# Transformer block: layer normalisation, windowed attention, top-2 mixture of experts

A Trainium2 kernel in raw Bass, and a series of changes to it. Each change is traced through the code, then its result is given.

The kernel runs three stages, norm_project, attend and experts, each a block in which five engines follow their own instruction streams and meet through semaphores, most of which begin at START. norm_project normalises the tokens, computes queries, keys, values and router logits as split high and low parts, and stores the queries and keys to DRAM. attend goes through 8 batches of 16 heads: the sync engine loads stacks of heads, the tensor engine forms scores, transposes and weighted values in PSUM banks, the scalar and vector engines compute and split the weights, and gpsimd places the values and adds the bias to xb. The output projection of each batch but the last runs during the next batch and shares bank_m with the transposes of the softmax inverses. The top-2 routing table is built during attention, the weights of all experts but the last are loaded into g.pool meanwhile, and the experts stage then gathers rows by that table.

## The inputs

The reference program's inputs, by name, type and shape:

~~~text
L0_attn_x: float32 [8, 512, 256]
L0_attn_Wqkv: float32 [256, 768]
L0_attn_bqkv: float32 [768]
L0_attn_Wout: float32 [256, 256]
L0_attn_bout: float32 [256]
L0_ffn_router_w: float32 [256, 8]
L0_ffn_router_b: float32 [8]
L0_ffn_w1: float32 [8, 256, 1024]
L0_ffn_b1: float32 [8, 1024]
L0_ffn_w2: float32 [8, 1024, 256]
L0_ffn_b2: float32 [8, 256]
~~~

## The kernel

This version passes the check below. Parts that the changes do not touch are left out, as marked.

~~~python
import math
from contextlib import ExitStack
import concourse.bass as bass
from concourse import mybir
from concourse.alu_op_type import AluOpType as ALU
F32 = mybir.dt.float32
F32R = mybir.dt.float32r
I32 = mybir.dt.int32
U32 = mybir.dt.uint32
ACT = mybir.ActivationFunctionType
AX = mybir.AxisListType.X
P = 128
B, N, D = 8, 512, 256
T = B * N
H, DH = 16, 16
HALF = 64
E, F = 8, 1024
DC = D // P
FC = F // P
TB = N // P
NT = T // P
HC = P // DH
ROWS = 2 * P
STEPS = (2 * T + E * (ROWS - 1)) // ROWS
RING = 3
assert STEPS % RING == 0
SLOTS = STEPS * ROWS
HT = SLOTS // P
EPS = 1e-5
GP = 2
GROUPS = H // (2 * GP)
STACK = 12 * 16
WIDE = 3 * D + 2 * E
QW = N + HALF
SENT = -(-2 * NT // (B - 2))
LAST_SENT = 2 * NT - SENT * (B - 3)
QK_SPLIT = 4 * 2 * DC * N
SCALE = -DH ** -0.5
FAR = 3.0e38
# ... lines 40 to 46 left out
START = 1
def start(eng, sems):
    for sem in sems:
        eng.sem_inc(sem, START)
# ... lines 51 to 63 left out
def norm_project(nc, g):
    with ExitStack() as ctx:
        def sb(name, shape, dt=F32):
            return ctx.enter_context(nc.sbuf_tensor(name, shape, dt))
        by = {"sp": [], "pool": [], "v": [], "act": [], "pe": []}
        def sem(name, engine):
            by[engine].append(ctx.enter_context(nc.semaphore(name)))
            return by[engine][-1]
        ps = ctx.enter_context(nc.psum_tensor("ps_project", [P, 8, 512], F32))
# ... lines 73 to 107 left out
        s_tr = sem("s_tr", "pe")
        s_hi = sem("s_hi", "act")
        s_lo = sem("s_lo", "v")
        s_lglo = sem("s_lglo", "v")
        s_lgout = sem("s_lgout", "v")
        s_qk = sem("s_qk", "pe")
        s_qkhi = sem("s_qkhi", "act")
        s_bq = sem("s_bq", "act")
        s_qklo = sem("s_qklo", "v")
        s_qkstore = [sem("s_qkstore0", "sp"), sem("s_qkstore1", "sp")]
        s_v = sem("s_v", "pe")
        s_vhi = sem("s_vhi", "act")
        s_vlo = sem("s_vlo", "v")
        bank_t, bank_qk, bank_v = (0, 1), (2, 3), 4
        qk_hi = g.pool[:, 0:2 * 2 * DC * N].rearrange("p (r m n) -> p r m n", r=2, m=2 * DC)
        qk_lo = g.pool[:, 2 * 2 * DC * N:4 * 2 * DC * N].rearrange("p (r m n) -> p r m n", r=2, m=2 * DC)
        x_rows = g.x.rearrange("b (t p) d -> b p t d", p=P)
        xn_rows = g.xn_dram.rearrange("(b t p) d -> b p t d", t=TB, p=P)
        QK0 = START + 1
        def more(b, ahead):
            return not isinstance(b, int) or b + ahead < B
        def each_batch(eng, batch):
            with eng.Fori(0, B // 2 - 1) as pair:
                for par in range(2):
                    batch(2 * pair + par, par)
            for par in range(2):
                batch(B - 2 + par, par)
        def v_tiles(n):
            return ps[:, bank_v + 2 * n:bank_v + 2 * n + 2, 0:D].rearrange("p t (c d) -> p t c d", c=DC)
        with nc.Block() as block:
            @block.sync
            def _(sp):
                start(sp, by["sp"])
                start(sp, g.s_stack)
                def load(b, par):
                    sp.dma_start(x[:, par], x_rows[ds(b, 1)].rearrange("b p t d -> (b p) t d")
                                 ).then_inc(s_x, 16)
                load(0, 0)
                sp.dma_start(w_raw[:], g.Wqkv.rearrange("(c p) n -> p c n", p=P)).then_inc(s_w, 16)
                sp.dma_start(rw_raw[:], g.router_w.rearrange("(c p) e -> p c e", p=P)).then_inc(s_w, 16)
                sp.dma_start(rb[:], g.router_b.partition_broadcast(P)).then_inc(s_w, 16)
                sp.dma_start(b_qk[:], g.bqk_cols).then_inc(s_w, 16)
                sp.wait_ge(s_x, 16 + START)
                load(1, 1)
                def store_xn(b, par):
                    sp.dma_start(xn_rows[ds(b, 1)].rearrange("b p t d -> (b p) t d"),
                                 xn[:, par]).then_inc(s_xnout, 16)
                sp.wait_ge(s_xn, 1 + START)
# ... lines 156 to 158 left out
                def batch(b, par):
                    for half in range(2):
                        m = slice(half * DC, (half + 1) * DC)
                        sp.wait_ge(s_qklo, 4 * b + DC * half + DC + QK0)
                        sp.sem_inc(g.tick, 1)
                        for split, of in ((g.hi_dram, qk_hi), (g.lo_dram, qk_lo)):
                            sp.dma_start(split[ds(b, 1), m].rearrange("b m p n -> (b p) m n"),
                                         of[:, par, m]).then_inc(s_qkstore[par], 16)
                        if half == 0 and more(b, 1):
                            sp.wait_ge(s_xn, b + 2 + START)
                            sp.sem_inc(g.tick, 1)
                            if more(b, 3):
                                sp.wait_ge(s_x, 16 * b + 48 + START)
                                sp.sem_inc(g.tick, 1)
                                load(b + 3, 1 - par)
                            sp.wait_ge(s_xnout, 16 * b + 16 + START)
                            sp.sem_inc(g.tick, 1)
                            store_xn(b + 1, 1 - par)
# ... lines 177 to 179 left out
                for par in range(2):
                    sp.wait_ge(s_qkstore[par], 32 * (B - 4) + START)
                sp.wait_ge(s_zero, 3 + START)
                sp.dma_start(g.table_dram.rearrange("(p h) w -> p h w", p=P), g.plain.bitcast(F32)
                             ).then_inc(s_table, 16)
                batch(B - 4, 0)
                load_stack(sp, g, 0, 0)
                batch(B - 3, 1)
                load_stack(sp, g, 0, 1)
                batch(B - 2, 0)
                batch(B - 1, 1)
                sp.wait_ge(s_table, 16 + START)
                sp.wait_ge(s_xnout, 16 * B + START)
                for par in range(2):
                    sp.wait_ge(s_qkstore[par], 32 * B + START)
            @block.gpsimd
            def _(pool):
                start(pool, by["pool"])
                pool.memset(g.ident[:], 0.0).then_inc(s_ident, 1)
                pool.wait_ge(s_ident, 1 + START)
                pool.affine_select(out=g.ident[:], in_=g.ident[:], compare_op=ALU.not_equal, fill=1.0,
                                   base=0, pattern=[[-1, P]], channel_multiplier=1).then_inc(s_ident, 1)
                pool.memset(g.q_st[:].bitcast(F32), 0.0).then_inc(s_zero, 1)
                pool.memset(g.k_st[:].rearrange("p r a n -> p (r a n)").bitcast(F32), 0.0).then_inc(s_zero, 1)
# ... lines 204 to 224 left out
                pool.iota(g.token, [[P, NT]], base=0, channel_multiplier=1,
                          allow_small_or_imprecise_dtypes=True).then_inc(s_const, 1)
                pool.wait_ge(s_const, 3 + START)
                pool.affine_select(out=g.band[:], in_=g.band[:], compare_op=ALU.is_ge, fill=FAR, base=2 * HALF,
# ... lines 229 to 233 left out
            def _(v):
                start(v, by["v"])
                v.sem_inc(s_qklo, 1)
                def statistics(b, ring):
# ... lines 238 to 246 left out
                    v.wait_ge(s_stats, 2 * b + 2 + START)
                    v.tensor_scalar(var[:], mv[:, :, 1], EPS, None, ALU.add).then_inc(s_var, 1)
                def inverse_root(b, fresh=False):
                    if not fresh:
# ... lines 251 to 283 left out
                def batch(b, par):
                    for m in range(2 * DC):
                        if m == DC + 1 and more(b, 1):
                            lo_of_tokens(b + 1, 1 - par)
                        v.wait_ge(s_qkhi, 4 * b + m + 1 + START)
                        v.scalar_tensor_tensor(out=qk_lo[:, par, m].bitcast(F32R), in0=ps[:, bank_qk[m % 2], :],
                                               scalar=b_s[:, m:m + 1], in1=qk_hi[:, par, m],
                                               op0=ALU.add, op1=ALU.subtract).then_inc(s_qklo, 1)
                        if m == 0 and more(b, 1):
                            inverse_root(b + 1)
                        if m == 1 and more(b, 2):
                            statistics(b + 2, par)
                        if m >= DC:
                            n = m - DC
                            v.wait_ge(s_vhi, 2 * b + n + 1 + START)
                            v.tensor_tensor(g.v_of(b, 1, 2 * n).bitcast(F32R), v_tiles(n),
                                            g.v_of(b, 0, 2 * n), ALU.subtract).then_inc(s_vlo, 1)
                    lg_ps = ps[:, bank_v:bank_v + TB, D:D + 2 * E]
                    v.tensor_tensor(lg[:], lg_ps[:, :, E:2 * E],
                                    rb[:].unsqueeze(1).to_broadcast([P, TB, E]), ALU.add
                                    ).then_inc(s_lglo, 1)
                    v.wait_ge(s_lglo, b + 1 + START)
                    v.tensor_tensor(g.logits[:, ds(b * TB, TB), :], lg_ps[:, :, 0:E], lg[:], ALU.add
                                    ).then_inc(s_lgout, 1)
# ... lines 308 to 310 left out
            def _(act):
# ... lines 312 to 315 left out
                def hi_of_tokens(b, ring):
                    for c in range(DC):
                        act.wait_ge(s_tr, 2 * b + c + 1 + START)
                        act.activation(xt_hi[:, ring, c], ps[:, bank_t[c], :], ACT.Copy).then_inc(s_hi, 1)
                def norm(b, ring, fresh=False):
                    act.wait_ge(s_rstd, b + 1 + START)
# ... lines 322 to 339 left out
                def batch(b, par):
                    for m in range(2 * DC):
                        if m == DC + 1 and more(b, 1):
                            hi_of_tokens(b + 1, 1 - par)
                        act.wait_ge(s_qk, 4 * b + m + 1 + START)
                        if m == 0:
                            act.wait_ge(s_qkstore[par], 32 * (b - par) + START)
                            act.sem_inc(g.tick, 1)
                        act.activation(qk_hi[:, par, m].bitcast(F32R), ps[:, bank_qk[m % 2], :], ACT.Identity,
                                       bias=b_s[:, m:m + 1]).then_inc(s_qkhi, 1)
                        if m == 0 and more(b, 1):
                            variance_root(b + 1)
                        if m == 1 and more(b, 1):
                            norm(b + 1, 1 - par)
                        if m >= DC:
                            n = m - DC
                            act.wait_ge(s_v, 2 * b + n + 1 + START)
                            act.activation(g.v_of(b, 0, 2 * n).bitcast(F32R), v_tiles(n), ACT.Copy).then_inc(s_vhi, 1)
# ... lines 358 to 381 left out
                def batch(b, par):
                    hi, lo = xt_hi[:, par], xt_lo[:, par]
                    pe.wait_ge(s_lo, 2 * b + 2 + START)
                    pe.sem_inc(g.tick, 1)
                    for m in range(2 * DC):
                        pe.wait_ge(s_qklo, 4 * b + m - 1 + QK0)
                        n = 0
                        for c in range(DC):
                            for w, xx in ((w_hi, hi), (w_hi, lo), (w_lo, hi)):
                                ins = pe.matmul(ps[:, bank_qk[m % 2], :], w[:, c, m * P:(m + 1) * P],
                                                xx[:, c, :], start=(n == 0), stop=(n == 5))
                                n += 1
                        ins.then_inc(s_qk, 1)
                        if m == 1:
                            pe.wait_ge(s_vlo, 2 * b + START)
                            pe.sem_inc(g.tick, 1)
                            pe.wait_ge(s_lgout, b + START)
                        if m in (1, 2):
                            values(b, hi, lo, m - 1)
                        if m == 2 and more(b, 1):
                            transpose_tokens(b + 1, 1 - par)
                    values(b, hi, lo, 2)
                    values(b, hi, lo, 3)
                each_batch(pe, batch)
def attend(nc, g):
    with ExitStack() as ctx:
        def sb(name, shape, dt=F32):
            return ctx.enter_context(nc.sbuf_tensor(name, shape, dt))
        by = {"sp": [], "pool": [], "v": [], "act": [], "pe": []}
        def sem(name, engine):
            by[engine].append(ctx.enter_context(nc.semaphore(name)))
            return by[engine][-1]
        W = 2 * P
        SPAN = 3 * W + P
        WT = 4
        ps = ctx.enter_context(nc.psum_tensor("ps_attend", [P, 8, 512], F32))
# ... lines 418 to 490 left out
        s_sent = ctx.enter_context(nc.semaphore("s_sent"))
# ... lines 492 to 495 left out
        def at_tile(i):
            return slice(W * i, W * i + (P if i == TB - 1 else W))
# ... lines 498 to 502 left out
        with nc.Block() as block:
            @block.sync
            def _(sp):
                start(sp, by["sp"])
                sp.dma_start(wo_raw, g.Wout.rearrange("(c p) n -> p c n", p=P)).then_inc(s_in, 16)
                sp.dma_start(b_o[:], g.bout.partition_broadcast(P)).then_inc(s_in, 16)
                sp.dma_start(b_v[:], g.bqkv[2 * D:3 * D].rearrange("(c p) -> p c", p=P),
                             allow_slow_non_contiguous=True).then_inc(s_in, 16)
                def next_stack(b, n):
                    sp.wait_ge(s_s, heads * b + 2 * GP * (n - 1) + START)
                    sp.sem_inc(g.tick, 1)
                    load_stack(sp, g, b, n)
                def batch(b, first, last=False):
                    next_stack(b, 2)
                    next_stack(b, 3)
                    if not first:
                        sp.wait_ge(s_done, 2 * b + START)
                        sp.sem_inc(g.tick, 1)
                        sp.dma_start(out_rows[ds(b - 1, 1)].rearrange("b p t d -> (b p) t d"), xb[:]
                                     ).then_inc(s_out, 16)
                        sp.wait_ge(s_wload, 32 * b - 32 + START)
                        sp.sem_inc(g.tick, 1)
                        sp.dma_start(g.w1_of(b - 1), g.w1[ds(b - 1, 1)].rearrange("e (c p) f -> (e p) c f", p=P)
                                     ).then_inc(s_wload, 16)
                        sp.wait_ge(s_out, 16 * b + START)
                        sp.sem_inc(g.tick, 1)
                    sp.dma_start(xb[:], x_rows[ds(b, 1)].rearrange("b p t d -> (b p) t d")).then_inc(s_xb, 16)
                    if last:
                        sp.wait_ge(s_sent, 16 * 2 * NT)
                        sp.dma_start(g.rows[:], g.table_dram.rearrange("(p h) w -> p h w", p=P)
                                     ).then_inc(s_rows, 16)
                        for half in range(2):
                            m = slice(half * FC // 2, (half + 1) * FC // 2)
                            sp.wait_ge(s_vm, heads * b + HC * (half + 1) + START)
                            sp.dma_start(g.w2_of(b - 1)[:, m],
                                         g.w2[ds(b - 1, 1)].rearrange("e (m p) d -> (e p) m d", p=P)[:, m]
                                         ).then_inc(s_wload, 16)
                        sp.wait_ge(s_done, 2 * b + 2 + START)
                        sp.dma_start(out_rows[ds(b, 1)].rearrange("b p t d -> (b p) t d"), xb[:]).then_inc(s_out, 16)
                    else:
                        next_stack(b, 4)
                        if not first:
                            sp.dma_start(g.w2_of(b - 1), g.w2[ds(b - 1, 1)].rearrange("e (m p) d -> (e p) m d", p=P)
                                         ).then_inc(s_wload, 16)
                        next_stack(b, 5)
                batch(0, True)
                with sp.Fori(1, B - 1) as b:
                    batch(b, False)
                batch(B - 1, False, True)
                sp.wait_ge(s_rows, 16 + START)
                sp.wait_ge(s_out, 16 * B + START)
                sp.wait_ge(s_wload, 32 * (E - 1) + 16 + START)
            @block.gpsimd
            def _(pool):
                start(pool, by["pool"])
                def copy_entries(b, sent):
                    tiles = ds((b - 2) * SENT, sent)
                    pool.tensor_copy(entry[:, 0:sent], g.entry[:].rearrange("p t k w -> p (t k) w")[:, tiles, :]
# ... lines 561 to 564 left out
                    pool.sem_inc(g.tick, 1)
                def send(at):
                    pool.indirect_dma_start(
                        g.table_dram, bass.IndirectOffsetOnAxis(ap=entry_at[:, at:at + 1], axis=0),
                        entry[:, at, :], None, bounds_check=SLOTS - 1, oob_is_err=False).then_inc(s_sent, 16)
                def repeat_inverse(u):
                    pool.wait_ge(s_rec, u + 1 + START)
                    pool.sem_inc(g.tick, 1)
                    pool.tensor_copy(inv[:], inv_s[:].unsqueeze(3).to_broadcast([P, TB, HC, DH])).then_inc(s_inv, 1)
                def split_output(u, c, fresh):
                    pool.wait_ge(s_a, u + 1 + START)
                    pool.sem_inc(g.tick, 1)
                    if not fresh:
                        pool.wait_ge(s_proj, u - c + START)
                        pool.sem_inc(g.tick, 1)
                    pool.tensor_copy(a_hi[:, c], inv_t[:]).then_inc(s_ahi, 1)
                    pool.wait_ge(s_ahi, u + 1 + START)
                    pool.sem_inc(g.tick, 1)
                    pool.tensor_tensor(a_lo[:, c], inv_t[:], a_hi[:, c].bitcast(F32), ALU.subtract).then_inc(s_alo, 1)
                def batch(b, first, last):
                    second = isinstance(b, int) and b == 1
                    for n in range(heads):
                        m, j, ring = heads * b + n, n % HC, n % 2
                        if not (first and n < 2):
                            pool.wait_ge(s_pv, m - 1 + START)
                            pool.sem_inc(g.tick, 1)
                        old = DH * ((j - 2) % HC)
                        pool.memset(v_m[:, ring, :, :, old:old + DH].rearrange("p h t d -> p (h t) d").bitcast(F32), 0.0)
                        pool.tensor_copy(v_m[:, ring, :, :, DH * j:DH * (j + 1)].rearrange("p h t d -> p (h t) d"),
                                         g.v_chunk(b, n // HC)[:, :, DH * j:DH * (j + 1)]
                                         ).then_inc(s_vm, 1)
                        if j == HC - 1:
                            repeat_inverse(2 * b + n // HC)
                        if j == 1 and not (first and n == 1):
                            split_output(2 * b + n // HC - 1, (n // HC - 1) % DC, first)
                        if second and n == heads - 1:
                            pool.wait_ge(s_placed, 1 + START)
                        if not first and not second:
                            sent = LAST_SENT if last else SENT
                            if n == 2:
                                copy_entries(b, sent)
                            if 2 <= n <= sent // 2 + 1:
                                send(2 * n - 4)
                                send(2 * n - 3)
                            if n == sent // 2 + 2 and sent % 2:
                                send(sent - 1)
                            if n == heads - 2 and not last:
                                pool.wait_ge(s_sent, 16 * SENT * (b - 1))
                                pool.sem_inc(g.tick, 1)
                        if n == heads - TB:
                            if first:
                                pool.wait_ge(s_bo, 1 + START)
                            pool.wait_ge(s_xb, 16 * b + 16 + START)
                            pool.sem_inc(g.tick, 1)
                        if n >= heads - TB:
                            t = n - heads + TB
                            ins = pool.tensor_tensor(xb[:, t], xb[:, t], b_o[:], ALU.add)
                        if n == heads - 1:
                            ins.then_inc(s_biased, 1)
                batch(0, True, False)
                batch(1, False, False)
                with pool.Fori(2, B - 1) as b:
                    batch(b, False, False)
                batch(B - 1, False, True)
                split_output(2 * B - 1, DC - 1, False)
            @block.vector
            def _(v):
# ... lines 632 to 654 left out
                def invert(b, c, fresh):
                    u = 2 * b + c
                    v.wait_ge(s_exp, heads * b + HC * (c + 1) + START)
                    if not fresh:
                        v.wait_ge(s_inv, u + START)
                    v.reciprocal(inv_s[:], total[:, c]).then_inc(s_rec, 1)
                def normalise(u):
                    v.wait_ge(s_pv, HC * (u + 1) + START)
                    v.wait_ge(s_invs, u + 1 + START)
                    v.tensor_tensor(inv_t[:], ps[:, bank_o, :], inv_t[:], ALU.mult).then_inc(s_a, 1)
                def add_projected(b, h, bank=bank_m):
                    v.wait_ge(s_biased, b + 1 + START)
                    v.wait_ge(s_proj, 2 * b + h + 1 + START)
                    v.tensor_tensor(xb[:, 2 * h:2 * h + 2], ps[:, bank, :].rearrange("p (t d) -> p t d", d=D),
                                    xb[:, 2 * h:2 * h + 2], ALU.add).then_inc(s_done, 1)
                def per_tile(a):
                    return a.unsqueeze(2).to_broadcast([P, NT, E])
                order = g.expert_rank.unsqueeze(1).to_broadcast([P, NT, E])
                def find_top(n, part):
                    left = g.logits if n == 0 else rest
                    if part == 0:
                        v.tensor_reduce(top[:, n, :], left, AX, ALU.max).then_inc(s_top, 1)
                        v.wait_ge(s_top, 6 * n + 1 + START)
                        v.tensor_tensor(tied, left, per_tile(top[:, n, :]), ALU.is_equal).then_inc(s_top, 1)
                    elif part == 1:
                        v.wait_ge(s_top, 6 * n + 2 + START)
                        v.tensor_tensor(tied, tied, order, ALU.mult).then_inc(s_top, 1)
                        v.wait_ge(s_top, 6 * n + 3 + START)
                        v.tensor_reduce(win[:], tied, AX, ALU.max).then_inc(s_top, 1)
                    else:
                        v.wait_ge(s_top, 6 * n + 4 + START)
                        v.tensor_tensor(pick[:, n], order, per_tile(win[:]), ALU.is_equal).then_inc(s_top, 1)
                        v.wait_ge(s_top, 6 * n + 5 + START)
                        if n == 0:
                            v.scalar_tensor_tensor(out=rest, in0=pick[:, 0], scalar=-FAR, in1=left,
                                                   op0=ALU.mult, op1=ALU.add).then_inc(s_top, 1)
                            v.wait_ge(s_top, 6 + START)
                        else:
                            v.tensor_tensor(ratio[:], top[:, 1, :], top[:, 0, :], ALU.subtract).then_inc(s_gap, 1)
                            v.tensor_tensor(both, pick[:, 0], pick[:, 1], ALU.add).then_inc(s_pick, 1)
# ... lines 695 to 733 left out
                def write_entries():
# ... lines 735 to 737 left out
                    v.tensor_scalar(part_i[:, 0], row_i[:], P.bit_length() - 1, None, ALU.arith_shift_right)
                    v.tensor_scalar(part_i[:, 1], row_i[:], P - 1, None, ALU.bitwise_and).then_inc(s_rank, 1)
                    v.wait_ge(s_rank, 14 + START)
                    v.tensor_copy(part[:], part_i[:]).then_inc(s_rank, 1)
                    v.wait_ge(s_rank, 15 + START)
                    v.scalar_tensor_tensor(out=g.entry_at[:].rearrange("p t k -> p k t"), in0=part[:, 1],
                                           scalar=float(HT), in1=part[:, 0], op0=ALU.mult, op1=ALU.add)
                    v.wait_ge(s_ratio, 1 + START)
                    v.tensor_scalar(denom[:], ratio[:], 1.0, None, ALU.add).then_inc(s_rank, 1)
                    v.wait_ge(s_rank, 16 + START)
                    v.reciprocal(gate[:], denom[:]).then_inc(s_rank, 1)
# ... lines 749 to 753 left out
                def name_steps():
# ... lines 755 to 759 left out
                    v.wait_ge(s_rank, 19 + START)
                    v.tensor_scalar(g.step_expert[:], expert_f[:], float(E - 1), None, ALU.min)
                for k in range(WT - 1):
                    for half in range(2):
                        mask(0, k, half, True)
                def batch(b, first, last):
                    second = isinstance(b, int) and b == 1
                    for n in range(heads):
                        if n % HC == HC - 1:
                            invert(b, n // HC, first and n == HC - 1)
                        if n % HC == 1 and not (first and n == 1):
                            normalise(2 * b + n // HC - 1)
                        if n in (4, 6) and not first:
                            add_projected(b - 1, (n - 4) // 2)
                        if first and n in (3, 4, 5, 6, 11, 12):
                            k = (3, 4, 5, 6, 11, 12).index(n)
                            find_top(k // 3, k % 3)
                        if first and n == 14:
                            count_tokens()
                        if second and n == 3:
                            place_experts()
                        if second and n == 5:
                            place_tokens()
                        if second and n == 11:
                            write_entries()
                        if second and n == 13:
                            name_steps()
                        for half in range(2):
                            lo_of_weights(b, n, half)
                            if not (last and n + 3 >= heads):
                                mask(b, n + 3, half, first and n == 0)
                        if first and n == 3:
                            v.wait_ge(s_wohi, 1 + START)
                            v.tensor_tensor(wo_lo[:], wo_raw, wo_hi[:].bitcast(F32), ALU.subtract
                                            ).then_inc(s_wolo, 1)
                            v.wait_ge(s_bias, 1 + START)
                            v.tensor_tensor(b_o[:], b_o[:], ps[:, bank_m, 0:D], ALU.add).then_inc(s_bo, 1)
                batch(0, True, False)
                batch(1, False, False)
# ... lines 799 to 805 left out
            def _(act):
                start(act, by["act"])
                def exponentials(b, k, half):
                    m, c, j, ring = heads * b + k, k // HC % DC, k % HC, k % WT
                    if j == 0 and half == 0 and k:
                        act.wait_ge(s_rec, 2 * b + k // HC - 1 + START)
                    act.wait_ge(s_low, 2 * m + half + 1 + START)
                    for i in (2 * half, 2 * half + 1):
# ... lines 814 to 818 left out
                def hi_of_weights(b, k, fresh):
# ... lines 820 to 822 left out
                    for h in range(2):
                        act.wait_ge(s_t, 2 * m + h + 1 + START)
                        f, l = h * 512, min(SPAN, h * 512 + 512)
                        act.activation(pt[:, k % 2, 0, f:l], ps[:, bank_t[h], 0:l - f], ACT.Copy).then_inc(s_phi, 1)
                def inverse_out(u, fresh):
                    act.wait_ge(s_invt, u + 1 + START)
                    if not fresh:
                        act.wait_ge(s_alo, u + START)
                    act.activation(inv_t[:, HALF:N], ps[:, bank_m, 0:N - HALF], ACT.Copy)
                    act.activation(inv_t[:, 0:HALF], ps[:, bank_m, N - HALF:N], ACT.Copy).then_inc(s_invs, 1)
                exponentials(0, 0, 0)
                exponentials(0, 0, 1)
                exponentials(0, 1, 0)
                def batch(b, first, last):
                    for n in range(heads):
                        hi_of_weights(b, n, first and n < 2)
                        if not (last and n + 1 >= heads):
                            exponentials(b, n + 1, 1)
                        if n % HC == 0 and not (first and n == 0):
                            inverse_out(2 * b + n // HC - 1, first and n == HC)
                        if first and n == 13:
                            act.wait_ge(s_gap, 1 + START)
                            act.activation(ratio[:], ratio[:], ACT.Exp).then_inc(s_ratio, 1)
                        if first and n == 2:
                            act.wait_ge(s_in, 48 + START)
                            act.activation(wo_hi[:], wo_raw, ACT.Copy).then_inc(s_wohi, 1)
                        if not (last and n + 2 >= heads):
                            exponentials(b, n + 2, 0)
# ... lines 851 to 853 left out
            def _(pe):
                start(pe, by["pe"])
                def scores(b, k, fresh=False):
                    m, ring = heads * b + k, k % 2
                    group, a, h = k // (2 * GP), k // 2 % GP, k % 2
                    if k % (2 * GP) == 0:
                        pe.wait_ge(g.s_stack[group % 2], STACK * (GROUPS // 2 * b + group // 2 + 1) + START)
                    if not fresh:
                        pe.wait_ge(s_low, 2 * m - 2 + START)
                    at = (2 * GP * (group % 2) + 2 * a + h) * QW
                    q = q_st[:, at:at + QW + HALF]
                    kk = k_st[:, group % 2, a]
                    for i in range(TB - 1):
                        pe.matmul(ps[:, bank_s[ring][i // 2], W * (i % 2):W * (i % 2) + W],
                                  q[:, P * (i + 1):P * (i + 2)], kk[:, P * i:P * i + W], start=True, stop=True)
                    out = ps[:, bank_s[ring][1], W:W + P]
                    pe.matmul(out, q[:, N:N + P], kk[:, N - P:N], start=True, stop=False)
                    pe.matmul(out, q[:, 0:P], kk[:, 0:P], start=False, stop=True).then_inc(s_s, 1)
                def transposes(b, k, fresh):
                    m, ring = heads * b + k, k % WT
# ... lines 874 to 882 left out
                def weighted_values(b, k):
                    m, j, ring = heads * b + k, k % HC, k % 2
                    pe.wait_ge(s_vm, m + 1 + START)
                    pe.wait_ge(s_plo, 2 * m + 2 + START)
                    if j == 0:
                        pe.wait_ge(s_a, 2 * b + k // HC + START)
                    hi, lo = pt[:, ring, 0], pt[:, ring, 1]
                    for t, (a, z, o) in enumerate(((3 * HALF, 3 * P, 0), (3 * P, 5 * P, HALF),
                                                   (5 * P, 7 * P, 3 * HALF), (0, 3 * HALF, 5 * HALF))):
                        for p, (vv, w) in enumerate(((0, hi), (0, lo), (1, hi))):
                            rows = P if j == 0 and p == 0 else max(80, DH * (j + 1))
                            ins = pe.matmul(ps[0:rows, bank_o, o:o + z - a], v_m[:, ring, vv, t, 0:rows], w[:, a:z],
                                            start=(j == 0 and t == 0 and p == 0),
                                            stop=(j == HC - 1 and t == TB - 1 and p == 2),
                                            skip_group_check=True)
                    ins.then_inc(s_pv, 1)
                def transpose_inverse(u):
                    pe.wait_ge(s_inv, u + 1 + START)
                    for i in range(TB):
                        ins = pe.transpose(ps[:, bank_m, i * P:(i + 1) * P],
                                           inv[:, i].rearrange("p h d -> p (h d)"), g.ident[:])
                    ins.then_inc(s_invt, 1)
                def project(b, h, bank=bank_m):
                    pe.wait_ge(s_wolo, 1 + START)
                    pe.wait_ge(s_alo, 2 * b + 2 + START)
                    if bank == bank_m:
                        pe.wait_ge(s_done, 2 * b + h + START)
                    for t in range(2):
                        k = 0
                        tok = (2 * h + t) * P
                        for c in range(DC):
                            for a, w in ((a_hi, wo_hi), (a_lo, wo_hi), (a_hi, wo_lo)):
                                ins = pe.matmul(ps[:, bank, t * D:(t + 1) * D], a[:, c, tok:tok + P],
                                                w[:, c, :], start=(k == 0), stop=(k == 5))
                                k += 1
                    ins.then_inc(s_proj, 1)
                scores(0, 0, True)
                scores(0, 1, True)
                scores(0, 2)
                pe.wait_ge(s_in, 48 + START)
                for c in range(DC):
                    ins = pe.matmul(ps[:, bank_m, 0:D], b_v[:, c:c + 1].to_broadcast([P, P]), wo_raw[:, c, :],
                                    start=(c == 0), stop=(c == DC - 1))
                ins.then_inc(s_bias, 1)
                def batch(b, first, last):
                    for n in range(heads):
                        after_first = not (first and n == 0)
                        transposes(b, n, not after_first)
                        if n % HC == 0 and after_first:
                            transpose_inverse(2 * b + n // HC - 1)
                        if not (last and n + 3 >= heads):
                            scores(b, n + 3)
                        if after_first:
                            weighted_values(b, n - 1)
                        if n in (3, 5) and not first:
                            project(b - 1, (n - 3) // 2)
                        if first and n == 13:
                            sel = both.rearrange("p t e -> p (t e)")
                            pe.wait_ge(s_pick, 1 + START)
                            pe.wait_ge(s_invs, 1 + START)
                            pe.matmul(ps[:, bank_m, 0:NT * E], g.before, sel, start=True, stop=True).then_inc(s_count, 1)
                            pe.matmul(ps[:, bank_m, NT * E:2 * NT * E], g.ones, sel, start=True, stop=True,
                                      skip_group_check=True).then_inc(s_count, 1)
                each_batch(pe, batch)
                transpose_inverse(2 * B - 1)
                weighted_values(B - 1, heads - 1)
                project(B - 1, 0)
                project(B - 1, 1, bank_t[0])
def experts(nc, g):
    with ExitStack() as ctx:
        def sb(name, shape, dt=F32):
            return ctx.enter_context(nc.sbuf_tensor(name, shape, dt))
        by = {"sp": [], "pool": [], "v": [], "act": [], "pe": []}
        def sem(name, engine):
            by[engine].append(ctx.enter_context(nc.semaphore(name)))
            return by[engine][-1]
        def dma_sem(name):
            return ctx.enter_context(nc.semaphore(name))
        ps = ctx.enter_context(nc.psum_tensor("ps_experts", [P, 8, 512], F32))
# ... lines 962 to 1002 left out
        FG, MG = F // 2, FC // 2
# ... lines 1004 to 1006 left out
        with nc.Block() as block:
            @block.sync
            def _(sp):
                start(sp, by["sp"])
                sp.dma_start(b1[:], g.b1_cols).then_inc(s_b1, 16)
                sp.wait_ge(s_tr, 1 + START)
                sp.dma_start(b2[:], g.b2.partition_broadcast(P)).then_inc(s_b2, 16)
                sp.wait_ge(s_b2, 16 + START)
                sp.dma_start(g.w1_of(E - 1), g.w1[E - 1].rearrange("(c p) f -> p c f", p=P)).then_inc(s_last, 16)
                sp.dma_start(g.w2_of(E - 1), g.w2[E - 1].rearrange("(m p) d -> p m d", p=P)).then_inc(s_last, 16)
                sp.wait_ge(s_last, 32 + START)
                sp.sem_inc(s_landed, 2)
            @block.gpsimd
            def _(pool):
                start(pool, by["pool"])
                def gather(s, row_step, ring):
                    pool.tensor_copy(index[:, ring], g.rows[:, ds(2 * row_step, 2), 0].bitcast(U32)).then_inc(s_idx, 1)
                    pool.wait_ge(s_idx, s + 1 + START)
                    pool.sem_inc(g.tick, 1)
# ... lines 1026 to 1035 left out
                with pool.Fori(0, STEPS // RING) as trip:
                    for turn in range(RING):
                        s = RING * trip + turn
                        pool.tensor_copy(target[:], g.rows[:, ds(2 * s, 2), 0].bitcast(U32)).then_inc(s_target, 1)
                        pool.wait_ge(s_target, s + 1 + START)
                        pool.sem_inc(g.tick, 1)
# ... lines 1042 to 1212 left out
def build(nc, g):
    with ExitStack() as ctx:
        def sb(name, shape, dt=F32):
            return ctx.enter_context(nc.sbuf_tensor(name, shape, dt))
        g.xn_dram = nc.dram_tensor("xn_rows", (T, D), F32).ap()
        g.hi_dram = nc.dram_tensor("qk_hi", (B, 2 * DC, P, N), F32).ap()
        g.lo_dram = nc.dram_tensor("qk_lo", (B, 2 * DC, P, N), F32).ap()
        g.table_dram = nc.dram_tensor("table", (SLOTS, 2), F32).ap()
# ... lines 1221 to 1254 left out
        def v_chunk(b, c):
            return g.pool[:, ds(b * per_batch + start + c * per_chunk, per_chunk)].rearrange("p (h d) -> p h d", d=P)
        def v_of(b, split, t):
            return g.pool[:, ds(b * per_batch + start, per_batch)].rearrange(
                "p (c s t d) -> p s t c d", c=DC, s=2, t=TB)[:, split, t:t + 2]
        def w1_of(e):
            return g.pool[:, ds(e * per_expert, DC * F)].rearrange("p (c f) -> p c f", c=DC)
        def w2_of(e):
            return g.pool[:, ds(e * per_expert + DC * F, FC * D)].rearrange("p (m d) -> p m d", m=FC)
        g.v_of, g.v_chunk, g.w1_of, g.w2_of = v_of, v_chunk, w1_of, w2_of
        g.tick = ctx.enter_context(nc.semaphore("tick"))
        g.s_stack = [ctx.enter_context(nc.semaphore(f"s_stack{ring}")) for ring in range(2)]
        g.hi_rows = g.hi_dram.rearrange("b (w c) (a h r) n -> b w c h r a n", w=2, h=2, r=DH)
        g.lo_rows = g.lo_dram.rearrange("b (w c) (a h r) n -> b w c h r a n", w=2, h=2, r=DH)
        with ExitStack() as front:
            g.q_st = front.enter_context(nc.sbuf_tensor("q_st", [P, 4 * GP * QW + HALF], F32R))
            g.q_heads = g.q_st[:, HALF:HALF + 4 * GP * QW].rearrange("p (r a h n) -> p r a h n", r=2, a=GP, h=2)[:, :, :, :, 0:N]
            g.band = front.enter_context(nc.sbuf_tensor("band", [P, 2 * P], F32))
            g.edge = front.enter_context(nc.sbuf_tensor("edge", [P, P], F32))
            g.v_m = front.enter_context(nc.sbuf_tensor("v_m", [P, 2, 2, TB, P], F32R))
            g.k_st = front.enter_context(nc.sbuf_tensor("k_st", [P, 2, GP, N], F32R))
# ... lines 1276 to 1284 left out
def kernel(**inputs):
# ... lines 1286 to 1289 left out
    g = Shared({
        name: nc.dram_tensor(f"in_{name}", a.shape, mybir.dt.from_np(a.dtype), kind="ExternalInput").ap()
        for name, a in arrays.items()})
    g.out = nc.dram_tensor("out", (B, N, D), F32, kind="ExternalOutput").ap()
# ... lines 1294 to 1297 left out
~~~

## The check

Each version is built for the chip and then run in the instruction-level simulator with its race detector on. The run must end, and the outputs must be finite and agree with the reference within bounds. A version can fail by a data race (a PSUM bank conflict among them), a semaphore race, a deadlock, NaN or inf, wrong values, a read of memory that it has not written, or a refusal by the build. The simulator fills memory that was never written with NaN and refuses most reads of bytes that still belong to an earlier tile.

## Change 1, to the kernel above

~~~diff
--- before.py
+++ after.py
@@ -936,6 +936,12 @@
                             weighted_values(b, n - 1)
                         if n in (3, 5) and not first:
                             project(b - 1, (n - 3) // 2)
+                        if first and n == 1:
+                            pe.wait_ge(s_in, 48 + START)
+                            for c in range(DC):
+                                ins = pe.matmul(ps[:, bank_m, 0:D], b_v[:, c:c + 1].to_broadcast([P, P]),
+                                                wo_raw[:, c, :], start=(c == 0), stop=(c == DC - 1))
+                            ins.then_inc(s_bias, 1)
                         if first and n == 13:
                             sel = both.rearrange("p t e -> p (t e)")
                             pe.wait_ge(s_pick, 1 + START)
~~~

The change adds, in the tensor engine's first batch at n == 1, a group of bias matmuls into bank_m that increments s_bias, and keeps the identical group issued before the loop. Two things are to be checked: whether the vector engine's read of bank_m into b_o, behind s_bias at 1 + START, follows every write of both groups, and whether bank_m holds nothing still needed when the second group starts.

The first group alone brings s_bias to 1 + START. Ahead of that wait, however, the vector engine waits with `v.wait_ge(s_wohi, 1 + START)`. The scalar engine issues the wo_hi copy at n == 2, behind `hi_of_weights(b, n, first and n < 2)`, whose `act.wait_ge(s_t, 2 * m + h + 1 + START)` asks for 6 + START, the transposes of head 2. The tensor engine opens step 2 with those transposes, after the second group that closes step 1. The Trainium skill's page "TensorE: Matmul & The Clock Gate" states that matmuls complete in program order, so the read into b_o follows both groups.

In the first batch the users of bank_m come later: transpose_inverse from n == 8, project only when `not first`, the routing counts at n == 13. At n == 1 the bank holds only the first group's sum, still unread. `start=(c == 0)` overwrites it from the same b_v and wo_raw, giving the same sum. s_bias ends at 2 + START, which the `wait_ge` accepts.

Verdict: it passes the check.

Result: the version passed the check.

## Change 2, to the kernel above

~~~diff
--- before.py
+++ after.py
@@ -928,6 +928,9 @@
                     for n in range(heads):
                         after_first = not (first and n == 0)
                         transposes(b, n, not after_first)
+                        if n == HC and not first:
+                            pe.wait_ge(s_done, 2 * b + START)
+                            pe.sem_inc(g.tick, 1)
                         if n % HC == 0 and after_first:
                             transpose_inverse(2 * b + n // HC - 1)
                         if not (last and n + 3 >= heads):
~~~

The change makes the tensor engine wait, at n == HC of every batch but the first, for s_done at 2 * b + START before transpose_inverse, and then increment g.tick. Two things are to be checked: whether s_done can reach that value without any work the tensor engine issues after the wait, and whether transpose_inverse writes bank_m only after add_projected has read the projection from it.

Each add_projected call raises s_done by one. In batch b the vector engine calls it for batch b - 1 at n == 4 and n == 6, so the second call brings s_done to 2 * b + START: 3 for b = 1, 15 for b = 7. The calls wait for s_biased at b + START, from the end of gpsimd's batch b - 1, and for s_proj up to 2 * b + START, which `project(b - 1, (n - 3) // 2)` supplies at the tensor engine's n == 3 and n == 5. Vector steps before 6 mask no head beyond 8, whose scores are issued at n == 5. All of it precedes the wait at n == 8, so no circle closes.

project(b - 1, 1) fills bank_m at n == 5, and the instruction that reads it carries `.then_inc(s_done, 1)`. transpose_inverse(2 * b) stands behind the new wait, so its write follows that read. The s_inv wait gives the same order: s_inv needs s_rec, raised by invert at n == 7, behind add_projected at n == 6.

Verdict: it passes the check.

Result: the version passed the check.

## Change 3, to the kernel above

~~~diff
--- before.py
+++ after.py
@@ -520,13 +520,17 @@
                         sp.sem_inc(g.tick, 1)
                         sp.dma_start(out_rows[ds(b - 1, 1)].rearrange("b p t d -> (b p) t d"), xb[:]
                                      ).then_inc(s_out, 16)
+                    if not last:
+                        next_stack(b, 4)
+                    if not first:
+                        sp.wait_ge(s_out, 16 * b + START)
+                        sp.sem_inc(g.tick, 1)
+                    sp.dma_start(xb[:], x_rows[ds(b, 1)].rearrange("b p t d -> (b p) t d")).then_inc(s_xb, 16)
+                    if not first:
                         sp.wait_ge(s_wload, 32 * b - 32 + START)
                         sp.sem_inc(g.tick, 1)
                         sp.dma_start(g.w1_of(b - 1), g.w1[ds(b - 1, 1)].rearrange("e (c p) f -> (e p) c f", p=P)
                                      ).then_inc(s_wload, 16)
-                        sp.wait_ge(s_out, 16 * b + START)
-                        sp.sem_inc(g.tick, 1)
-                    sp.dma_start(xb[:], x_rows[ds(b, 1)].rearrange("b p t d -> (b p) t d")).then_inc(s_xb, 16)
                     if last:
                         sp.wait_ge(s_sent, 16 * 2 * NT)
                         sp.dma_start(g.rows[:], g.table_dram.rearrange("(p h) w -> p h w", p=P)
@@ -540,7 +544,6 @@
                         sp.wait_ge(s_done, 2 * b + 2 + START)
                         sp.dma_start(out_rows[ds(b, 1)].rearrange("b p t d -> (b p) t d"), xb[:]).then_inc(s_out, 16)
                     else:
-                        next_stack(b, 4)
                         if not first:
                             sp.dma_start(g.w2_of(b - 1), g.w2[ds(b - 1, 1)].rearrange("e (m p) d -> (e p) m d", p=P)
                                          ).then_inc(s_wload, 16)
@@ -611,13 +614,12 @@
                             if n == heads - 2 and not last:
                                 pool.wait_ge(s_sent, 16 * SENT * (b - 1))
                                 pool.sem_inc(g.tick, 1)
-                        if n == heads - TB:
+                        if n == heads - 3:
                             if first:
                                 pool.wait_ge(s_bo, 1 + START)
                             pool.wait_ge(s_xb, 16 * b + 16 + START)
                             pool.sem_inc(g.tick, 1)
-                        if n >= heads - TB:
-                            t = n - heads + TB
+                        for t in {heads - 3: (0,), heads - 2: (1, 2), heads - 1: (3,)}.get(n, ()):
                             ins = pool.tensor_tensor(xb[:, t], xb[:, t], b_o[:], ALU.add)
                         if n == heads - 1:
                             ins.then_inc(s_biased, 1)
@@ -769,8 +771,8 @@
                             invert(b, n // HC, first and n == HC - 1)
                         if n % HC == 1 and not (first and n == 1):
                             normalise(2 * b + n // HC - 1)
-                        if n in (4, 6) and not first:
-                            add_projected(b - 1, (n - 4) // 2)
+                        if n in (5, 8) and not first:
+                            add_projected(b - 1, (n - 5) // 3)
                         if first and n in (3, 4, 5, 6, 11, 12):
                             k = (3, 4, 5, 6, 11, 12).index(n)
                             find_top(k // 3, k % 3)
@@ -902,7 +904,7 @@
                         ins = pe.transpose(ps[:, bank_m, i * P:(i + 1) * P],
                                            inv[:, i].rearrange("p h d -> p (h d)"), g.ident[:])
                     ins.then_inc(s_invt, 1)
-                def project(b, h, bank=bank_m):
+                def project(b, h, part=None, bank=bank_m):
                     pe.wait_ge(s_wolo, 1 + START)
                     pe.wait_ge(s_alo, 2 * b + 2 + START)
                     if bank == bank_m:
@@ -934,8 +936,8 @@
                             scores(b, n + 3)
                         if after_first:
                             weighted_values(b, n - 1)
-                        if n in (3, 5) and not first:
-                            project(b - 1, (n - 3) // 2)
+                        if 2 <= n <= 7 and not first:
+                            project(b - 1, (n - 2) // 3, (n - 2) % 3)
                         if first and n == 13:
                             sel = both.rearrange("p t e -> p (t e)")
                             pe.wait_ge(s_pick, 1 + START)
@@ -947,7 +949,7 @@
                 transpose_inverse(2 * B - 1)
                 weighted_values(B - 1, heads - 1)
                 project(B - 1, 0)
-                project(B - 1, 1, bank_t[0])
+                project(B - 1, 1, bank=bank_t[0])
 def experts(nc, g):
     with ExitStack() as ctx:
         def sb(name, shape, dt=F32):
~~~

The change reorders the sync engine's xb, w1 and stack loads, shifts the bias adds and add_projected, and calls project at six values of n with a new part argument. Two things are to be checked: whether s_proj rises in the steps that add_projected and split_output count on, with bank_m complete and stable when read, and whether the new sync order lets s_xb reach its wait without a circular wait.

project gains `part=None`, but its body never uses it. Each call at n = 2 to 7 therefore issues all 12 matmuls into bank_m and ends in `ins.then_inc(s_proj, 1)`: six increments per batch where the waits count two. In batch 1 the calls at n == 2, 3 and 4 all have h = 0, and their guard `pe.wait_ge(s_done, 2 * b + h + START)` asks only for START. At its n == 5, add_projected(0, 0) waits for s_proj at 1 + START, which the call at n == 2 already satisfies. The call at n == 4 is the tensor engine's last work of that step, behind scores and weighted_values, so results of those say nothing about it. Its matmuls can write bank_m while the vector engine reads it into xb.

The sync order holds. next_stack(b, 4) needs scores of head 11, issued at n == 8, while gpsimd waits for s_xb only at n == 13. add_projected at n == 8 also loses its order before transpose_inverse, but that comes after the read at n == 5, where the race is met first.

Verdict: it fails with a data race.

Result: the version failed with a data race.

~~~text
PsumBankConflict: PSUM bank conflict (core 0): DVE READ(ps_attend) and the earlier PE WRITE(ps_attend) both use PSUM bank 7, partitions 0-31, and nothing orders them: the earlier instruction is PE instruction #1003 and engine DVE is only synchronized with PE instructions through #979. Two engines may not access one 2048-byte PSUM bank within the same 32-partition quadrant at the same time, reads included and whether or not their bytes overlap (here partitions 0-127 on PE and 0-127 on DVE): the bank is one single-ported RAM per partition and the hardware does not arbitrate. On trn2 the NEFF runs to completion and NRT reports TRAINIUM_NC_ERROR_TYPE_PSUM_COLLISION (NRT_EXEC_COMPLETED_WITH_ERR, code 1004), a colliding read can return corrupted data and a colliding Activation or DVE write is mostly dropped; measured for every pairing of a PE write, an Activation read or write and a DVE read or write in one block, clean across quadrants and across banks. Order the two with a semaphore wait, or put them on different banks. (neuron-cc's scheduler fences such pairs, in a pass concourse does not run; Tile serializes the accesses to each PSUM bank.)
[cut]
~~~

## Change 4, to the kernel above

~~~diff
--- before.py
+++ after.py
@@ -520,13 +520,17 @@
                         sp.sem_inc(g.tick, 1)
                         sp.dma_start(out_rows[ds(b - 1, 1)].rearrange("b p t d -> (b p) t d"), xb[:]
                                      ).then_inc(s_out, 16)
+                    if not last:
+                        next_stack(b, 4)
+                    if not first:
+                        sp.wait_ge(s_out, 16 * b + START)
+                        sp.sem_inc(g.tick, 1)
+                    sp.dma_start(xb[:], x_rows[ds(b, 1)].rearrange("b p t d -> (b p) t d")).then_inc(s_xb, 16)
+                    if not first:
                         sp.wait_ge(s_wload, 32 * b - 32 + START)
                         sp.sem_inc(g.tick, 1)
                         sp.dma_start(g.w1_of(b - 1), g.w1[ds(b - 1, 1)].rearrange("e (c p) f -> (e p) c f", p=P)
                                      ).then_inc(s_wload, 16)
-                        sp.wait_ge(s_out, 16 * b + START)
-                        sp.sem_inc(g.tick, 1)
-                    sp.dma_start(xb[:], x_rows[ds(b, 1)].rearrange("b p t d -> (b p) t d")).then_inc(s_xb, 16)
                     if last:
                         sp.wait_ge(s_sent, 16 * 2 * NT)
                         sp.dma_start(g.rows[:], g.table_dram.rearrange("(p h) w -> p h w", p=P)
@@ -540,7 +544,6 @@
                         sp.wait_ge(s_done, 2 * b + 2 + START)
                         sp.dma_start(out_rows[ds(b, 1)].rearrange("b p t d -> (b p) t d"), xb[:]).then_inc(s_out, 16)
                     else:
-                        next_stack(b, 4)
                         if not first:
                             sp.dma_start(g.w2_of(b - 1), g.w2[ds(b - 1, 1)].rearrange("e (m p) d -> (e p) m d", p=P)
                                          ).then_inc(s_wload, 16)
@@ -611,13 +614,12 @@
                             if n == heads - 2 and not last:
                                 pool.wait_ge(s_sent, 16 * SENT * (b - 1))
                                 pool.sem_inc(g.tick, 1)
-                        if n == heads - TB:
+                        if n == heads - 3:
                             if first:
                                 pool.wait_ge(s_bo, 1 + START)
                             pool.wait_ge(s_xb, 16 * b + 16 + START)
                             pool.sem_inc(g.tick, 1)
-                        if n >= heads - TB:
-                            t = n - heads + TB
+                        for t in {heads - 3: (0,), heads - 2: (1, 2), heads - 1: (3,)}.get(n, ()):
                             ins = pool.tensor_tensor(xb[:, t], xb[:, t], b_o[:], ALU.add)
                         if n == heads - 1:
                             ins.then_inc(s_biased, 1)
@@ -769,8 +771,8 @@
                             invert(b, n // HC, first and n == HC - 1)
                         if n % HC == 1 and not (first and n == 1):
                             normalise(2 * b + n // HC - 1)
-                        if n in (4, 6) and not first:
-                            add_projected(b - 1, (n - 4) // 2)
+                        if n in (5, 8) and not first:
+                            add_projected(b - 1, (n - 5) // 3)
                         if first and n in (3, 4, 5, 6, 11, 12):
                             k = (3, 4, 5, 6, 11, 12).index(n)
                             find_top(k // 3, k % 3)
@@ -902,20 +904,21 @@
                         ins = pe.transpose(ps[:, bank_m, i * P:(i + 1) * P],
                                            inv[:, i].rearrange("p h d -> p (h d)"), g.ident[:])
                     ins.then_inc(s_invt, 1)
-                def project(b, h, bank=bank_m):
+                def project(b, h, part=None, bank=bank_m):
                     pe.wait_ge(s_wolo, 1 + START)
                     pe.wait_ge(s_alo, 2 * b + 2 + START)
                     if bank == bank_m:
                         pe.wait_ge(s_done, 2 * b + h + START)
-                    for t in range(2):
-                        k = 0
-                        tok = (2 * h + t) * P
-                        for c in range(DC):
-                            for a, w in ((a_hi, wo_hi), (a_lo, wo_hi), (a_hi, wo_lo)):
-                                ins = pe.matmul(ps[:, bank, t * D:(t + 1) * D], a[:, c, tok:tok + P],
-                                                w[:, c, :], start=(k == 0), stop=(k == 5))
-                                k += 1
-                    ins.then_inc(s_proj, 1)
+                    products = [(t, c, a, w) for t in range(2) for c in range(DC)
+                                for a, w in ((a_hi, wo_hi), (a_lo, wo_hi), (a_hi, wo_lo))]
+                    third = len(products) // 3
+                    for k, (t, c, a, w) in enumerate(products):
+                        if part is None or k // third == part:
+                            tok = (2 * h + t) * P
+                            ins = pe.matmul(ps[:, bank, t * D:(t + 1) * D], a[:, c, tok:tok + P], w[:, c, :],
+                                            start=(k % 6 == 0), stop=(k % 6 == 5), skip_group_check=True)
+                    if part in (None, 2):
+                        ins.then_inc(s_proj, 1)
                 scores(0, 0, True)
                 scores(0, 1, True)
                 scores(0, 2)
@@ -934,8 +937,8 @@
                             scores(b, n + 3)
                         if after_first:
                             weighted_values(b, n - 1)
-                        if n in (3, 5) and not first:
-                            project(b - 1, (n - 3) // 2)
+                        if 2 <= n <= 7 and not first:
+                            project(b - 1, (n - 2) // 3, (n - 2) % 3)
                         if first and n == 13:
                             sel = both.rearrange("p t e -> p (t e)")
                             pe.wait_ge(s_pick, 1 + START)
@@ -947,7 +950,7 @@
                 transpose_inverse(2 * B - 1)
                 weighted_values(B - 1, heads - 1)
                 project(B - 1, 0)
-                project(B - 1, 1, bank_t[0])
+                project(B - 1, 1, bank=bank_t[0])
 def experts(nc, g):
     with ExitStack() as ctx:
         def sb(name, shape, dt=F32):
~~~

The change splits each projection half into three parts issued at successive n, shifts add_projected and the bias adds, and reorders the sync engine's xb, w1 and stack loads. Two things are to be checked: whether next_stack(b, 4) ahead of the xb load leaves no circular wait among the engines, and whether each half's sums in bank_m stay intact across its parts until s_proj reports them complete.

next_stack(b, 4) waits for s_s at 16 * b + 12 + START, the scores of head 11, issued by the tensor engine at n == 8. Gpsimd asks for s_xb only at n == 13, after its s_vm for head 13, and the tensor engine's work up to those scores needs values of heads up to 6 and the inverse from gpsimd's n == 7. The xb load behind next_stack is not needed for any of that, so no circle closes.

A half has 12 products, four per part, with starts at k = 0 and 6. Its parts fall at n = 2, 3, 4 or 5, 6, 7, and only part 2 raises s_proj, so the sums are whole when reported. The second half is read by add_projected(b - 1, 1) at the vector engine's n == 8. At its own n == 8 the tensor engine issues transpose_inverse(2 * b) into bank_m, with no wait of its own but that for s_inv. s_inv comes from repeat_inverse at n == 7, behind s_rec, raised by invert at the vector engine's n == 7, one step before that read. Nothing in this chain waits for the read, so the transpose can write bank_m during it.

Verdict: it fails with a data race.

Result: the version failed with a data race.

~~~text
PsumBankConflict: PSUM bank conflict (core 0): PE WRITE(ps_attend) and the earlier DVE READ(ps_attend) both use PSUM bank 7, partitions 0-31, and nothing orders them: the earlier instruction is DVE instruction #511 and engine PE is only synchronized with DVE instructions through #506. Two engines may not access one 2048-byte PSUM bank within the same 32-partition quadrant at the same time, reads included and whether or not their bytes overlap (here partitions 0-127 on DVE and 0-127 on PE): the bank is one single-ported RAM per partition and the hardware does not arbitrate. On trn2 the NEFF runs to completion and NRT reports TRAINIUM_NC_ERROR_TYPE_PSUM_COLLISION (NRT_EXEC_COMPLETED_WITH_ERR, code 1004), a colliding read can return corrupted data and a colliding Activation or DVE write is mostly dropped; measured for every pairing of a PE write, an Activation read or write and a DVE read or write in one block, clean across quadrants and across banks. Order the two with a semaphore wait, or put them on different banks. (neuron-cc's scheduler fences such pairs, in a pass concourse does not run; Tile serializes the accesses to each PSUM bank.)
[cut]
~~~

## Change 5, on top of change 1

This one passes the check and is taken as given; later changes start from it.

~~~diff
--- before.py
+++ after.py
@@ -114,7 +114,7 @@
         s_qkhi = sem("s_qkhi", "act")
         s_bq = sem("s_bq", "act")
         s_qklo = sem("s_qklo", "v")
-        s_qkstore = [sem("s_qkstore0", "sp"), sem("s_qkstore1", "sp")]
+        s_qkstore = g.s_qkstore
         s_v = sem("s_v", "pe")
         s_vhi = sem("s_vhi", "act")
         s_vlo = sem("s_vlo", "v")
@@ -139,6 +139,7 @@
             def _(sp):
                 start(sp, by["sp"])
                 start(sp, g.s_stack)
+                start(sp, g.s_qkstore)
                 def load(b, par):
                     sp.dma_start(x[:, par], x_rows[ds(b, 1)].rearrange("b p t d -> (b p) t d")
                                  ).then_inc(s_x, 16)
@@ -190,8 +191,6 @@
                 batch(B - 1, 1)
                 sp.wait_ge(s_table, 16 + START)
                 sp.wait_ge(s_xnout, 16 * B + START)
-                for par in range(2):
-                    sp.wait_ge(s_qkstore[par], 32 * B + START)
             @block.gpsimd
             def _(pool):
                 start(pool, by["pool"])
@@ -527,6 +526,9 @@
                         sp.wait_ge(s_out, 16 * b + START)
                         sp.sem_inc(g.tick, 1)
                     sp.dma_start(xb[:], x_rows[ds(b, 1)].rearrange("b p t d -> (b p) t d")).then_inc(s_xb, 16)
+                    if first:
+                        for par in range(2):
+                            sp.wait_ge(g.s_qkstore[par], 32 * B + START)
                     if last:
                         sp.wait_ge(s_sent, 16 * 2 * NT)
                         sp.dma_start(g.rows[:], g.table_dram.rearrange("(p h) w -> p h w", p=P)
@@ -603,11 +605,8 @@
                             sent = LAST_SENT if last else SENT
                             if n == 2:
                                 copy_entries(b, sent)
-                            if 2 <= n <= sent // 2 + 1:
-                                send(2 * n - 4)
-                                send(2 * n - 3)
-                            if n == sent // 2 + 2 and sent % 2:
-                                send(sent - 1)
+                            if 2 <= n < 2 + sent:
+                                send(n - 2)
                             if n == heads - 2 and not last:
                                 pool.wait_ge(s_sent, 16 * SENT * (b - 1))
                                 pool.sem_inc(g.tick, 1)
@@ -919,11 +918,6 @@
                 scores(0, 0, True)
                 scores(0, 1, True)
                 scores(0, 2)
-                pe.wait_ge(s_in, 48 + START)
-                for c in range(DC):
-                    ins = pe.matmul(ps[:, bank_m, 0:D], b_v[:, c:c + 1].to_broadcast([P, P]), wo_raw[:, c, :],
-                                    start=(c == 0), stop=(c == DC - 1))
-                ins.then_inc(s_bias, 1)
                 def batch(b, first, last):
                     for n in range(heads):
                         after_first = not (first and n == 0)
@@ -1269,6 +1263,7 @@
             return g.pool[:, ds(e * per_expert + DC * F, FC * D)].rearrange("p (m d) -> p m d", m=FC)
         g.v_of, g.v_chunk, g.w1_of, g.w2_of = v_of, v_chunk, w1_of, w2_of
         g.tick = ctx.enter_context(nc.semaphore("tick"))
+        g.s_qkstore = [ctx.enter_context(nc.semaphore(f"s_qkstore{par}")) for par in range(2)]
         g.s_stack = [ctx.enter_context(nc.semaphore(f"s_stack{ring}")) for ring in range(2)]
         g.hi_rows = g.hi_dram.rearrange("b (w c) (a h r) n -> b w c h r a n", w=2, h=2, r=DH)
         g.lo_rows = g.lo_dram.rearrange("b (w c) (a h r) n -> b w c h r a n", w=2, h=2, r=DH)
~~~

## Change 6, on top of change 5

~~~diff
--- before.py
+++ after.py
@@ -526,9 +526,6 @@
                         sp.wait_ge(s_out, 16 * b + START)
                         sp.sem_inc(g.tick, 1)
                     sp.dma_start(xb[:], x_rows[ds(b, 1)].rearrange("b p t d -> (b p) t d")).then_inc(s_xb, 16)
-                    if first:
-                        for par in range(2):
-                            sp.wait_ge(g.s_qkstore[par], 32 * B + START)
                     if last:
                         sp.wait_ge(s_sent, 16 * 2 * NT)
                         sp.dma_start(g.rows[:], g.table_dram.rearrange("(p h) w -> p h w", p=P)
~~~

The change removes the sync engine's wait for s_qkstore at 32 * B + START from attend's first batch. Two things are to be checked: whether every load_stack from hi_dram and lo_dram is still ordered after the stores of the rows it reads, and whether every later write to the parts of g.pool that hold qk_hi and qk_lo is still ordered after the stores that read them.

Each batch adds 4 * 16 = 64 to its parity's s_qkstore. In norm_project the sync engine still waits for 32 * (B - 4) = 128 plus START, which covers batches 0 to 3. Rows of batch 4 are first loaded by next_stack(3, 4). Before that, from batch 1 on, the sync queue waits for s_done at 2 * b + START; s_done needs s_biased, and gpsimd raises s_biased only after s_xb reaches 16 + START. Batch 0's xb load is issued by SP behind all the stores, and both move 128 partitions, hence 16 engines. The Trainium skill's page "DMA: Bandwidth & Descriptors" states that each engine's semaphore increment lands only after every earlier write from that engine. The full 16 thus means that every store has landed.

qk_hi and qk_lo fill columns 0 to 8191 of g.pool. The removed wait bore only on what SP issues after it; there the writers are w1_of and w2_of, at least 4096 columns per expert, so experts 0 and 1. The first, w1_of(0), follows batch 1's s_done wait. Finished stores have finished reading, so these writes are ordered too.

Verdict: it passes the check.

Result: the version passed the check.
